# A change to a kernel

A Trainium2 kernel in raw Bass. Each change is traced through the code before it is run; then its result is given, and at the end why.

## The inputs

The reference program's inputs, by name, type and shape:

~~~text
x: float32 [2, 1024, 256]
ctx_1024: float32 [2, 77, 256]
mask_BxS2_bk0: bool [2, 77]
g_xattn: float32 [1]
g_ffn: float32 [1]
L0_xattn_W: float32 [256, 256]
L0_xattn_b: float32 [256]
L0_ffn_w_router: float32 [256, 8]
L0_ffn_fc1_w: float32 [8, 256, 512]
L0_ffn_fc2_w: float32 [8, 256, 256]
L0_ffn_gate_w: float32 [256, 512]
L0_ffn_up_w: float32 [256, 512]
L0_ffn_down_w: float32 [512, 256]
~~~

## The kernel

This version passes the check below. Parts that the changes do not touch are left out, as marked.

~~~python
import concourse.bass as bass
from concourse import mybir
from contextlib import ExitStack
F32 = mybir.dt.float32
F32R = mybir.dt.float32r
BF16 = mybir.dt.bfloat16
I32 = mybir.dt.int32
U8 = mybir.dt.uint8
ALU = mybir.AluOpType
ACT = mybir.ActivationFunctionType
X = mybir.AxisListType.X
P = 128
B, S, D = 2, 1024, 256
J = 77
E, I = 8, 256
F = 512
TOK = B * S
NT = TOK // P
TB = S // P
NG = 8
GT = NT // NG
GN = GT * P
K = D // P
# ... lines 24 to 26 left out
ST = SN // P
UNITS = NS * FC
REGION = TOK + P
PAD_ROW = E * REGION
ROW = D + 4
N_TILES = (2 * TOK + E * (P - 1)) // P
NOWHERE = 1.0e6
BIG = 1.0e30
EPS = 1e-5
SCH = 6
WCH = 3 * E
CHUNKS = SCH + WCH
# ... lines 39 to 46 stand in the diff
    parts = nc.dram_tensor("parts", [2 * TOK, D], F32).ap()
    x_v = x.rearrange("b (p t) d -> b p t d", t=TB)
    out_v = out.rearrange("b (p t) d -> b p t d", t=TB)
    parts_v = parts.rearrange("(k b p t) d -> k b p t d", k=2, b=B, t=TB)
    with ExitStack() as ctx:
        here = [16640]
        def at_byte(name, shape, dt, byte):
            return nc.alloc_sbuf_tensor_at(name, shape, dt, offset=byte)
        def sb(name, shape, dt=F32):
            n = 1
            for d in shape[1:]:
                n *= d
            n *= 2 if dt is BF16 else 1 if dt is U8 else 4
            h = at_byte(name, shape, dt, here[0])
            here[0] += (n + 31) // 32 * 32
            return h
        def sem(name):
            return ctx.enter_context(nc.semaphore(name))
# ... lines 65 to 73 left out
        hrows = sb("hrows", [P, NT, ROW])
# ... lines 75 to 86 left out
        xp = [at_byte(f"xp{i}", [P, K, GN], F32, a1 + 8192 + 2048 * i) for i in range(2)]
        wt = at_byte("wt", [P, K, D], F32, a1 + 12288)
        y_sb_ = at_byte("y_ctx", [J, B, D], F32, a1 + 14336)
        yT = at_byte("yT", [P, K, B * J], F32, a1 + 16384)
        yp = at_byte("yp", [P, K, B * J], F32, a1 + 17664)
        a2 = a1 + 18944
        s_in = [at_byte(f"s_in{i}", [P, GT, J], F32, a2 + 640 * i) for i in range(2)]
        eT = [at_byte(f"eT{i}", [J, GN], F32, a2 + 1280 + 1024 * i) for i in range(2)]
# ... lines 95 to 106 stand in the diff
        m_xt_lo = at_byte("m_xt_lo", [P, 2, D], F32R, ht_hi_at + 2048)
        y_out = at_byte("y_out", [P, SLOTS, D], F32, ht_hi_at + 4096)
        low_buf = at_byte("low_buf", [P, NT, D], F32, sw_at)
        high_buf = at_byte("high_buf", [P, NT, D], F32, ht_lo_at)
        ident = sb("ident", [P, P])
        ones = sb("ones", [P, P], BF16)
        before = sb("before", [P, P], BF16)
# ... lines 114 to 118 left out
        tgh = sb("tgh", [P, 2])
# ... lines 120 to 133 left out
        s_inv = sb("s_inv", [P, NT])
        s_coef = sb("s_coef", [P, NT])
        pick = sb("pick", [P, NT, E], BF16)
        mx = sb("mx", [P, 2, NT])
        idx = sb("idx", [P, 2, NT])
# ... lines 139 to 146 stand in the diff
        e9 = sb("e9", [P, E + 1])
        down3 = sb("down3", [P, SLOTS])
        cnt = sb("cnt", [P, E])
        cnti = sb("cnti", [P, 3, E], I32)
        cum = sb("cum", [P, 5, E])
# ... lines 152 to 163 left out
        assert here[0] <= 229376, here[0]
        bank = [ctx.enter_context(nc.psum_tensor(f"bank{i}", [P, 512], F32)) for i in range(8)]
        GU = ((bank[0], bank[1]), (bank[2], bank[3]))
        BD = (bank[4], bank[7])
        BP = (bank[1], bank[7])
# ... lines 169 to 175 stand in the diff
        s = {n: sem(n) for n in names}
        x_in = [sem(f"x_in{g}") for g in range(NG)]
        small_in, wt_in, yT_in, y_in, mask_in = (sem(n) for n in ("small_in", "wt_in", "yT_in", "y_in", "mask_in"))
        chunk_in = [sem(f"chunk_in{i}") for i in range(CHUNKS // 2)]
        tile_in = [sem(f"tile_in{i}") for i in range(SLOTS)]
# ... lines 181 to 183 left out
        def after(eng, name, value):
            if not (isinstance(value, int) and value <= 0):
                eng.wait_ge(s[name], value)
# ... lines 187 to 189 left out
        def bc_mid(ap, n):
            return ap.unsqueeze(1).broadcast_to([ap.shape[0], n, ap.shape[1]])
        def bc_last(ap, n):
            return ap.unsqueeze(2).broadcast_to([ap.shape[0], ap.shape[1], n])
        def at(t3, i):
            return t3[:, bass.ds(i, 1), :].rearrange("p a d -> p (a d)")
        def batch_of(g):
            return g // (NG // B)
        def chunk_bufs(i):
            c = ORDER[i]
            raw_, hi_, lo_ = (sw_raw, sw_hi, sw_lo) if c < SCH else (ew_raw, ew_hi, ew_lo)
# ... lines 201 to 209 stand in the diff
            eng.tensor_tensor(out=lo_, in0=raw_, in1=hi_.bitcast(F32), op=ALU.subtract)\
                .then_inc(s["chunk_lp" if by_pool(i) else "chunk_lv"], 1)
        block = ctx.enter_context(nc.Block())
        @block.sync
        def _(sp):
            def load_x(g):
                b, t = g // (NG // B), GT * (g % (NG // B))
# ... lines 217 to 224 stand in the diff
                c = ORDER[i]
                to = sw_raw[:, c:c + 2, :] if c < SCH else ew_raw[:, c - SCH:c - SCH + 2, :]
                sp.dma_start(to, chunks[c:c + 2].rearrange("c p n -> p c n")).then_inc(chunk_in[i // 2], 16)
            after(sp, "const_r", 6)
            sp.dma_start(rows[PAD_ROW:PAD_ROW + P, :], pad_rows[:]).then_inc(s["pads"], 16)
            after(sp, "tb", 2)
            for e in range(E):
                c = sp.value_load(cnti[0:1, 0, e:e + 1], min_val=0, max_val=TOK)
                sp.dma_start(rows[bass.ds(c + e * REGION, P), :], pad_rows[:]).then_inc(s["pads"], 16)
            after(sp, "pads", 16 * (E + 1))
            after(sp, "scattered", 16 * 2 * NT)
            after(sp, "tiles_known", 3)
            def load_tile(t, p):
# ... lines 238 to 240 left out
                sp.dma_start(hrows[:, p, :], rows[bass.ds(off, P), :]).then_inc(tile_in[p], 16)
# ... lines 242 to 249 left out
            for part, landed, buf in ((0, low_in, low_buf), (1, high_in, high_buf)):
# ... lines 251 to 253 left out
                for p in range(SLOTS):
                    sp.wait_ge(part_out[p], n[p])
# ... lines 256 to 263 left out
        def _(pool):
# ... lines 265 to 278 left out
            def rstd_first(g0, g1):
                pool.wait_ge(s["mean1"], g1)
                rstd("1", slice(GT * g0, GT * g1), ve1, mv1, nm1, rs1).then_inc(s["rstd1"], g1 - g0)
            def norm_first(g):
                after(pool, "rstd1", g + 1)
                after(pool, "xt_ps", g - 1)
                for j in range(GT):
                    i = GT * g + j
                    pool.tensor_scalar(xn[g % 2][:, j, :], acc[:, i, :], nm1[:, i:i + 1], rs1[:, i:i + 1],
                                       ALU.add, ALU.mult).then_inc(s["xn_ready"], 1)
            def rstd_second(g):
                pool.wait_ge(s["mean2"], g + 1)
                sl = slice(GT * g, GT * g + GT)
                rstd("2", sl, ve2, mv2, nm2, rs2).then_inc(s["pow2"], 1)
                pool.wait_ge(s["pow2"], g + 1)
                pool.tensor_tensor(out=nb2[:, sl], in0=nm2[:, sl], in1=rs2[:, sl], op=ALU.mult).then_inc(s["rstd2"], 1)
# ... lines 295 to 297 left out
            pool.memset(ones[:], 1.0).then_inc(s["const_c"], 1)
# ... lines 299 to 304 left out
                                                 (down3, -1, SLOTS, SLOTS - 1, 0)):
                pool.iota(t_[:], pattern=[[step_, n_]], base=base_, channel_multiplier=by_row,
                          allow_small_or_imprecise_dtypes=True).then_inc(s["const_c"], 1)
            pool.iota(hrows[:, :, D].rearrange("p (b t) -> p b t", b=B), pattern=[[S, B], [1, TB]], base=0,
                      channel_multiplier=TB, allow_small_or_imprecise_dtypes=True).then_inc(s["const_r"], 1)
# ... lines 310 to 317 stand in the diff
                    norm_first(t + 1)
# ... lines 319 to 339 stand in the diff
                pool.indirect_dma_start(
                    out=parts, out_offset=bass.IndirectOffsetOnAxis(ap=dst[p][:, 0:1], axis=0),
                    in_=y_out[:, p, :], in_offset=None, bounds_check=2 * TOK - 1, oob_is_err=False,
                ).then_inc(part_out[p], 16)
# ... lines 344 to 349 left out
        def _(a):
# ... lines 351 to 355 left out
            def cut_hi(i):
                a.wait_ge(chunk_in[i // 2], 16)
                if i == IN_A:
                    after(a, "mt_ps", NG)
                if i == CHUNKS - 4:
                    after(a, "tiles_known", 3)
                hi(chunk_bufs(i)[1], chunk_bufs(i)[0], "chunk_h")
            a.wait_ge(small_in, 16)
            a.activation(tg[:], sm[:, 0:2], ACT.Tanh).then_inc(s["tanh_g"], 1)
            hi(wr[:, :, 0:E], wr_raw, "wr_h")
            def context_relu():
                after(a, "yp_ps", 1)
                for o in range(K):
                    a.activation(yp[:, o, :], bank[7][:, o * B * J:(o + 1) * B * J], ACT.Relu, bias=bcol[:, o:o + 1])\
                        .then_inc(s["yp_r"], 1)
            def copy_xt(g):
                after(a, "xt_ps", g + 1)
                after(a, "xp_ps", K * (g - 1))
                hi(xt[g % 2][:], bank[0][:], "xt")
            def project_relu(g):
                after(a, "sc_ps", g - 1)
                for o in range(K):
                    after(a, "xp_ps", K * g + o + 1)
                    a.activation(xp[g % 2][:, o, :], BP[o][:, 0:GN], ACT.Relu, bias=bcol[:, o:o + 1])\
                        .then_inc(s["xp"], 1)
            def softmax_exp(g):
                after(a, "sc_max", g + 1)
                for j in range(GT):
                    i = GT * g + j
                    a.activation(s_in[g % 2][:, j, :], s_in[g % 2][:, j, :], ACT.Exp, bias=s_max[:, i:i + 1],
                                 accum_out=s_sum[:, i:i + 1]).then_inc(s["sc_exp"], 1)
            def copy_eT(g):
                after(a, "eT_ps", g + 1)
                after(a, "mt_ps", g - 1)
                hi(eT[g % 2][:], bank[3][0:J, 0:GN], "eT")
            def norm_second(g):
                after(a, "rstd2", g + 1)
                for j in range(GT):
                    i = GT * g + j
                    a.activation(hrows[:, i, 0:D], acc[:, i, :], ACT.Identity, bias=nb2[:, i:i + 1],
                                 scale=rs2[:, i:i + 1]).then_inc(s["h_ready"], 1)
            def turn_h(g):
                after(a, "hT_ps", g + 1)
                hi(ht_hi[:, :, g * GN:(g + 1) * GN], bank[5][:].rearrange("p (k n) -> p k n", k=K), "ht_h")
            def silu(n):
                after(a, "gate_ps", n + 1)
                after(a, "act_l", n - 1)
                a.activation(act[:, n % 2, :], GU[n % 2][0][:], ACT.Silu).then_inc(s["sil"], 1)
            def silu_hi(n):
# ... lines 405 to 449 stand in the diff
                hi(m_xt_hi[:, p, :], M_X[p][:, 0:D], "xT_h")
            def m_silu(t, p):
                after(a, "h1_ps", t + 1)
                after(a, "aT_ps", t - 1)
# ... lines 454 to 496 left out
        def _(v):
            TT, TS, STT = v.tensor_tensor, v.tensor_scalar, v.scalar_tensor_tensor
            def lo(out_, in_, hi_, name):
                return TT(out_, in_, hi_.bitcast(F32), ALU.subtract).then_inc(s[name], 1)
            def stats_first(g):
# ... lines 502 to 505 left out
                for j in range(GT):
                    ins = v.bn_aggr(mv1[:, GT * g + j, :], st1[:, GT * g + j, :])
                ins.then_inc(s["mean1"], 1)
            def softmax_in(g):
                after(v, "sc_ps", g + 1)
                after(v, "eT_ps", g - 1)
                TT(s_in[g % 2][:], bank[2][:, 0:GT * J].rearrange("p (t j) -> p t j", t=GT),
                   bc_mid(mbias[:, batch_of(g), :], GT), ALU.add).then_inc(s["sc_in"], 1)
                after(v, "sc_in", g + 1)
                v.tensor_reduce(s_max[:, GT * g:GT * g + GT], s_in[g % 2][:], X, ALU.max, negate=True)\
                    .then_inc(s["sc_max"], 1)
            def softmax_out(g):
                sl = slice(GT * g, GT * g + GT)
                after(v, "sc_exp", GT * (g + 1))
                v.reciprocal(s_inv[:, sl], s_sum[:, sl]).then_inc(s["s_inv"], 1)
                after(v, "s_inv", g + 1)
                TS(s_coef[:, sl], s_inv[:, sl], tg[:, 0:1], None, ALU.mult).then_inc(s["coef"], 1)
            def residual(g):
                after(v, "mt_ps", g + 1)
                after(v, "coef", g + 1)
                for j in range(GT):
                    i = GT * g + j
                    STT(out=acc[:, i, :], in0=bank[4][:, j * D:j * D + D], scalar=s_coef[:, i:i + 1], in1=acc[:, i, :],
                        op0=ALU.mult, op1=ALU.add).then_inc(s["resid"], 1)
            def stats_second(g):
                for j in range(GT):
                    after(v, "resid", GT * g + j + 1)
                    v.bn_stats(st2[:, GT * g + j, :], acc[:, GT * g + j, :]).then_inc(s["stats2"], 1)
                after(v, "stats2", GT * g + GT)
                for j in range(GT):
                    ins = v.bn_aggr(mv2[:, GT * g + j, :], st2[:, GT * g + j, :])
                ins.then_inc(s["mean2"], 1)
            def turn_h(g):
                after(v, "ht_h", g + 1)
                sl = slice(g * GN, (g + 1) * GN)
                lo(ht_lo[:, :, sl], bank[5][:].rearrange("p (k n) -> p k n", k=K), ht_hi[:, :, sl], "ht_l")
            def product(n):
                after(v, "sil", n + 1)
                after(v, "up_ps", n + 1)
                TT(act[:, n % 2, :], act[:, n % 2, :], GU[n % 2][1][:], ALU.mult).then_inc(s["prod"], 1)
            def product_lo(n):
                after(v, "act_h", n + 1)
                after(v, "dn_ps", n - 1)
                lo(act_lo[:, n % 2, :], act[:, n % 2, :], act_hi[:, n % 2, :], "act_l")
            def add_down(g):
                after(v, "dn_ps", FC * g + FC)
                for j in range(ST):
                    i = ST * g + j
                    STT(out=acc[:, i, :], in0=BD[j // 2][:, (j % 2) * D:(j % 2) * D + D], scalar=tg[:, 1:2],
                        in1=acc[:, i, :], op0=ALU.mult, op1=ALU.add).then_inc(s["dn_added"], 1)
            stats_first(0)
            stats_first(1)
            v.wait_ge(mask_in, 16)
            TS(mbias[:], mrow[:], -BIG, None, ALU.mult).then_inc(s["mask_b"], 1)
            after(v, "wr_h", 1)
            lo(wr[:, :, E:2 * E], wr_raw, wr[:, :, 0:E], "wr_l")
# ... lines 562 to 646 stand in the diff
            then(TS(cnti[:, 1, :], cnt[:], float(P - 1), None, ALU.add), "tb")
            then(TS(cnti[:, 2, :], cnti[:, 1, :], 7, None, ALU.arith_shift_right), "tb")
            then(v.tensor_copy(cum[:, 0, :], cnti[:, 2, :]), "tb")
            product(6)
            for i, d in enumerate((1, 2, 4)):
                v.tensor_copy(cum[:, i + 1, 0:d], cum[:, i, 0:d]).then_inc(s["tb"], 1)
                n["tb"] += 1
                then(TT(cum[:, i + 1, d:E], cum[:, i, d:E], cum[:, i, 0:E - d], ALU.add), "tb")
            for k in range(2):
                TS(turns_f[:, k, :], down3[:], cum[:, 3, E - 2 + k:E - 1 + k], None, ALU.add).then_inc(s["tb"], 1)
            n["tb"] += 2
            product_lo(6)
            v.wait_ge(s["tb"], n["tb"])
            then(v.tensor_copy(turns_i[:], turns_f[:]), "tb")
            TS(turns_n[:], turns_i[:], 2, 4, ALU.arith_shift_right, ALU.logical_shift_left).then_inc(s["tiles_known"], 1)
            then(TT(cmp9[:, :, 0:E], bc_mid(cum[:, 3, :], N_TILES), bc_last(tix[:], E), ALU.is_le), "tb")
            then(v.tensor_reduce(t_exp[:], cmp9[:, :, 0:E], X, ALU.add), "tb")
            TS(t_w[:], t_exp[:], float(E - 1), None, ALU.min).then_inc(s["tiles_known"], 1)
# ... lines 665 to 667 left out
            v.memset(cmp9b[:, :, E], float(PAD_ROW)).then_inc(s["tb"], 1)
            n["tb"] += 1
            then(STT(out=cmp9b[:, :, 0:E], in0=bc_last(tix[:], E), scalar=float(P), in1=bc_mid(cum[:, 2, :], N_TILES),
                     op0=ALU.mult, op1=ALU.add), "tb")
            product_lo(7)
            then(TT(cmp9[:], bc_mid(e9[:], N_TILES), bc_last(t_exp[:], E + 1), ALU.is_equal), "tb")
# ... lines 674 to 686 stand in the diff
            def m_dst(t, i, turns):
                v.wait_ge(tile_in[i], 16 * turns)
                TS(dst_tmp[:, bass.ds(t, 1)], hrows[:, i, D + 1:D + 2], t_exp[:, bass.ds(t, 1)], float(TOK),
                   ALU.not_equal, ALU.mult).then_inc(s["dst_t"], 1)
                after(v, "dst_t", t + 1)
                TT(dstf[:, bass.ds(t, 1)], dst_tmp[:, bass.ds(t, 1)], hrows[:, i, D:D + 1], ALU.add)\
                    .then_inc(s["dst_f"], 1)
                STT(out=w_t[:, bass.ds(t, 1)], in0=dst_tmp[:, bass.ds(t, 1)], scalar=hrows[:, i, D + 3:D + 4],
                    in1=hrows[:, i, D + 2:D + 3], op0=ALU.mult, op1=ALU.add).then_inc(s["w_f"], 1)
            def m_index(t, i, turns):
# ... lines 697 to 699 left out
                v.tensor_copy(dst[i][:], dstf[:, bass.ds(t, 1)]).then_inc(s["dst_i"], 1)
            def m_prod(t, p):
                after(v, "m_sil", t + 1)
                TT(act[:, p, 0:I], act[:, p, 0:I], M_H[p][:, I:2 * I], ALU.mult).then_inc(s["m_prod"], 1)
# ... lines 704 to 739 left out
            for g in range(NS):
                sl = slice(ST * g, ST * g + ST)
                v.wait_ge(low_in[g], 16)
                TT(acc[:, sl, :], acc[:, sl, :], low_buf[:, sl, :], ALU.add).then_inc(s["low_added"], 1)
            for g in range(NS):
                sl = slice(ST * g, ST * g + ST)
# ... lines 746 to 749 left out
        def _(pe):
            both = lambda h, l, *ix: (h[ix], l[ix])
            full_ = slice(None)
            def mm3(ps, lhs, rhs, n, first=True, last=True, lone=True):
                i, total, ins = 0, 3 * n, None
                for k in range(n):
                    (lh, ll), (rh, rl) = lhs(k), rhs(k)
                    for a, b in ((lh, rh), (lh, rl), (ll, rh)):
                        ins = pe.matmul(ps, a, b, start=first and i == 0, stop=last and i == total - 1,
                                        skip_group_check=not lone)
# ... lines 760 to 763 left out
            for o in range(K):
                for k in range(K):
                    ins = pe.matmul(bank[7][:, o * B * J:(o + 1) * B * J], wt[:, k, o * P:o * P + P], yT[:, k, :],
# ... lines 767 to 769 left out
            def turn_x(g):
                after(pe, "xn_ready", GT * (g + 1))
                after(pe, "xt", g)
                for k in range(K):
                    for j in range(GT):
                        ins = pe.transpose(bank[0][:, k * GN + j * P:k * GN + j * P + P],
                                           xn[g % 2][:, j, k * P:(k + 1) * P], ident[:])
                ins.then_inc(s["xt_ps"], 1)
            def project(g):
                after(pe, "xt", g + 1)
                after(pe, "xp", K * g)
                for o in range(K):
                    for k in range(K):
                        ins = pe.matmul(BP[o][:, 0:GN], wt[:, k, o * P:o * P + P], xt[g % 2][:, k, :],
                                        start=k == 0, stop=k == K - 1)
                    ins.then_inc(s["xp_ps"], 1)
            def scores(g):
                after(pe, "xp", K * (g + 1))
                after(pe, "sc_in", g)
                b = batch_of(g)
                for j in range(GT):
                    for k in range(K):
                        ins = pe.matmul(bank[2][:, j * J:(j + 1) * J], xp[g % 2][:, k, j * P:j * P + P],
                                        yp[:, k, b * J:(b + 1) * J], start=k == 0, stop=k == K - 1)
                ins.then_inc(s["sc_ps"], 1)
            def turn_e(g):
                after(pe, "sc_exp", GT * (g + 1))
                after(pe, "eT", g)
                for j in range(GT):
                    ins = pe.transpose(bank[3][0:J, j * P:(j + 1) * P], s_in[g % 2][:, j, :], ident[:])
                ins.then_inc(s["eT_ps"], 1)
            def matched(g):
                after(pe, "eT", g + 1)
                after(pe, "resid", GT * g)
                b = batch_of(g)
                for j in range(GT):
                    ins = pe.matmul(bank[4][:, j * D:j * D + D], eT[g % 2][:, j * P:j * P + P], y_sb_[:, b, :],
                                    start=True, stop=True)
                ins.then_inc(s["mt_ps"], 1)
            def turn_h(g):
                after(pe, "h_ready", GT * (g + 1))
                after(pe, "ht_l", g)
                for k in range(K):
                    for j in range(GT):
                        ins = pe.transpose(bank[5][:, k * GN + j * P:k * GN + j * P + P],
                                           hrows[:, GT * g + j, k * P:(k + 1) * P], ident[:])
                ins.then_inc(s["hT_ps"], 1)
            def router(g):
                after(pe, "ht_l", g + 1)
                for j in range(GT):
                    i = GT * g + j
                    at_ = i * 2 * E
                    for k in range(K):
                        pe.matmul(bank[6][:, at_:at_ + 2 * E], ht_hi[:, k, i * P:(i + 1) * P], wr[:, k, :],
                                  start=k == 0, stop=False, skip_group_check=True)
# ... lines 825 to 839 stand in the diff
                after(pe, "ht_l", (SN // GN) * (g + 1))
                after(pe, "chunk_lp", 2)
                after(pe, "chunk_lv", 2)
                after(pe, "prod", n - 1)
                for ps, c, name in ((GU[n % 2][0], 0, "gate_ps"), (GU[n % 2][1], 2, "up_ps")):
                    mm3(ps[:], lambda k: both(sw_hi, sw_lo, full_, c + k, slice(f * P, f * P + P)),
                        lambda k: both(ht_hi, ht_lo, full_, k, slice(g * SN, (g + 1) * SN)), K).then_inc(s[name], 1)
            def down(n):
                g, f = n // FC, n % FC
                after(pe, "chunk_lp", SCH // 2)
                after(pe, "chunk_lv", SCH // 2)
                after(pe, "act_l", n + 1)
                if f == 0:
                    after(pe, "dn_added", ST * g)
                for j in range(ST):
                    ins = mm3(BD[j // 2][:, (j % 2) * D:(j % 2) * D + D],
                              lambda k: both(act_hi, act_lo, full_, n % 2, slice(j * P, j * P + P)),
# ... lines 857 to 898 stand in the diff
                for k in range(K):
                    ins = pe.transpose(M_X[p][:, k * P:(k + 1) * P], hrows[:, i, k * P:(k + 1) * P], ident[:])
                ins.then_inc(s["xT_ps"], 1)
            def expert_of(t):
                return nc.values_load(t_w[0:1, bass.ds(t, 1)], engines=(mybir.EngineType.PE,), min_val=0,
# ... lines 904 to 911 left out
            def m_turn_a(t, p):
                after(pe, "m_prod", t + 1)
                after(pe, "aT_l", t - 1)
                for k in range(K):
                    ins = pe.transpose(M_A[p][:, k * P:(k + 1) * P], act[:, p, k * P:(k + 1) * P], ident[:])
                ins.then_inc(s["aT_ps"], 1)
            def m_down(t, p, e):
                after(pe, "aT_l", t + 1)
                after(pe, "y_sb", t - 1)
                mm3(M_Y[p][:, 0:D], lambda k: both(act_hi, act_lo, full_, p, slice(k * P, k * P + P)),
                    lambda k: weights(e, 2, k * D, k * D + D), K).then_inc(s["y2_ps"], 1)
# ... lines 923 to 930 left out
            after(pe, "tiles_known", 3)
# ... lines 932 to 957 left out
            t0 = SLOTS * turns_ + 4
# ... lines 959 to 962 left out
def kernel(**inputs):
# ... lines 964 to 975 left out
    down = lambda a: a.reshape(-1, 2, P, D).transpose(0, 2, 1, 3).reshape(-1, P, 512)
# ... lines 977 to 994 left out
~~~

## The check

Each version is built for the chip and then run in the instruction-level simulator with its race detector on. The run must end, and the outputs must be finite and agree with the reference within bounds. A version can fail by a data race, a semaphore race, a deadlock, NaN or inf, wrong values, a read of memory that it has not written, or a refusal by the build. The simulator fills memory that was never written with NaN and refuses most reads of bytes that still belong to an earlier tile. The race detector takes semaphore waits and drains, with what follows from them, as order. Queue order serves between TensorE's matmuls and transposes, except in the row-tile case below; on another engine it does not order a compute instruction's write after an earlier compute instruction's read, whatever the distance. It also counts as data races, when nothing orders them, two engines on one PSUM bank and 32-partition quadrant, reads included; two matmuls from different row tiles of one tiling mode into one bank and quadrant; and two Pool instructions in which different Q7 cores both read or both write the same 16 partitions, the cores being counted from each operand's start partition. A wait on an engine's compute instruction covers its earlier compute instructions. Most reads of SBUF or PSUM bytes last written under another tensor's name are refused, padding included.

## Change 1, to the kernel above

~~~diff
--- before.py
+++ after.py
@@ -39,8 +39,10 @@
 SLOTS = 4
 UNROLL = 6
 SMALL = 2 + K + K * E
-IN_A = 14
-BY_POOL = 22
+NH = 2
+HT = NT // NH
+IN_A = 8
+BY_POOL = 21
 ORDER = list(range(SCH + 8)) + list(range(SCH + 12, CHUNKS)) + list(range(SCH + 8, SCH + 12))
 def build(nc, x, ctx_t, ctx_in, mask, small, W_t, chunks, out):
     rows = nc.dram_tensor("rows", [PAD_ROW + P, ROW], F32).ap()
@@ -95,12 +97,12 @@
         mbias = at_byte("mbias", [P, B, J], F32, a2 + 3328)
         mrow = at_byte("mrow", [P, B, J], U8, a2 + 3968)
         a3 = ew_hi_at + 8 * 2048
-        lgl = at_byte("lgl", [P, NT, E], F32, a3)
-        lg = at_byte("lg", [P, NT, E], F32, a3 + 512)
-        qa = at_byte("qa", [P, NT, E], F32, a3 + 1024)
-        oh = at_byte("oh", [P, 2, NT, E], F32, a3 + 1536)
-        place = at_byte("place", [P, NT, E], F32, a3 + 2560)
-        q = at_byte("q", [P, 2, NT, E], F32, a3 + 3072)
+        lgx = at_byte("lgx", [P, HT, 2 * E], F32, a3)
+        lg = at_byte("lg", [P, HT, E], F32, a3 + 512)
+        qa = at_byte("qa", [P, HT, E], F32, a3 + 768)
+        oh = at_byte("oh", [P, 2, HT, E], F32, a3 + 1024)
+        place = at_byte("place", [P, HT, E], F32, a3 + 1536)
+        q = at_byte("q", [P, 2, HT, E], F32, a3 + 1792)
         cmp9 = at_byte("cmp9", [P, N_TILES, E + 1], F32, a3 + 4096)
         cmp9b = at_byte("cmp9b", [P, N_TILES, E + 1], F32, a3 + 4096 + 1408)
         m_xt_hi = at_byte("m_xt_hi", [P, 2, D], F32R, ht_hi_at)
@@ -139,8 +141,8 @@
         i_low = sb("i_low", [P, NT])
         low_first = sb("low_first", [P, NT])
         wsm = sb("wsm", [P, 4, NT])
-        slotf = sb("slotf", [P, 2, NT])
-        slot = sb("slot", [P, 2, NT], I32)
+        slotf = sb("slotf", [P, 2, HT])
+        slot = sb("slot", [P, NH, 2, HT], I32)
         e_m8 = sb("e_m8", [P, E])
         e_reg = sb("e_reg", [P, E])
         tix = sb("tix", [P, N_TILES])
@@ -169,7 +171,7 @@
         M_H, M_Y, M_A, M_X = (bank[0], bank[1]), (bank[4], bank[7]), (bank[2], bank[3]), (bank[5], bank[6])
         names = """const_i const_c const_r const_m stats1 mean1 pre1 rstd1 xn_ready yp_ps yp_r tanh_g tg_half mask_b wr_h wr_l
             xt_ps xt xp_ps xp sc_ps sc_in sc_max sc_exp eT_ps eT mt_ps s_inv coef resid stats2 mean2 pre2 pow2 rstd2 h_ready
-            hT_ps ht_h ht_l lg_ps rt picked rank_ps wts w_tanh fields slots scattered pads tb tiles_known
+            hT_ps ht_h ht_l lg_ps lg_read rt picked rank_ps placed wts w_sign w_tanh fields slots scattered pads tb tiles_known
             chunk_h chunk_lp chunk_lv gate_ps up_ps sil prod act_h act_l dn_ps dn_added
             xT_ps xT_h xT_l h1_ps m_sil m_prod aT_ps aT_h aT_l y2_ps y_sb dst_t dst_f w_f dst_i passed
             low_added done outs""".split()
@@ -201,9 +203,9 @@
             c = c if c < SCH else c - SCH
             return raw_[:, c, :], hi_[:, c, :], lo_[:, c, :]
         def by_pool(i):
-            return i % 2 == 0 if i < IN_A else i < BY_POOL
+            return i < IN_A or i >= BY_POOL
         def chunks_at(slot_):
-            return 1 if 1 <= slot_ <= NG else 2 if NG < slot_ else 0
+            return 1 if 1 <= slot_ <= NG else 0
         def cut_lo(eng, i):
             after(eng, "chunk_h", i + 1)
             raw_, hi_, lo_ = chunk_bufs(i)
@@ -217,8 +219,9 @@
                 sp.dma_start(acc[:, GT * g:GT * g + GT, :], x_v[b, :, t:t + GT, :]).then_inc(x_in[g], 16)
             load_x(0)
             sp.dma_start(sm[:], small).then_inc(small_in, 16)
+            sp.dma_start(mrow[:], mask).then_inc(mask_in, 16)
             load_x(1)
-            sp.dma_start(mrow[:], mask).then_inc(mask_in, 16)
+            sp.wait_ge(x_in[0], 16)
             for g in range(2, NG):
                 load_x(g)
             for i in range(0, CHUNKS, 2):
@@ -310,8 +313,44 @@
             pool.memset(pad_rows[:, 0:D], 0.0).then_inc(s["const_r"], 1)
             pool.memset(pad_rows[:, D:D + 1], NOWHERE).then_inc(s["const_r"], 1)
             pool.memset(pad_rows[:, D + 1:ROW], 0.0).then_inc(s["const_r"], 3)
+            def weigh(h):
+                sl = slice(HT * h, HT * h + HT)
+                after(pool, "picked", h + 1)
+                pool.tensor_tensor(out=low_first[:, sl], in0=idx[:, 0, sl], in1=idx[:, 1, sl], op=ALU.subtract)\
+                    .then_inc(s["wts"], 1)
+                pool.tensor_tensor(out=wsm[:, 1, sl], in0=mx[:, 0, sl], in1=mx[:, 1, sl], op=ALU.subtract)\
+                    .then_inc(s["wts"], 1)
+                pool.wait_ge(s["wts"], 6 * h + 2)
+                pool.tensor_scalar(i_low[:, sl], low_first[:, sl], 0.0, float(E), ALU.min, ALU.add).then_inc(s["wts"], 1)
+                pool.tensor_scalar(wsm[:, 0, sl], low_first[:, sl], 0.0, 2.0, ALU.is_lt, ALU.mult).then_inc(s["wts"], 1)
+                pool.wait_ge(s["wts"], 6 * h + 4)
+                pool.tensor_tensor(out=hrows[:, sl, D + 1], in0=i_low[:, sl], in1=idx[:, 1, sl], op=ALU.add)\
+                    .then_inc(s["fields"], 1)
+                pool.tensor_scalar(wsm[:, 0, sl], wsm[:, 0, sl], -1.0, None, ALU.add).then_inc(s["wts"], 1)
+                pool.wait_ge(s["wts"], 6 * h + 5)
+                pool.tensor_tensor(out=wsm[:, 2, sl], in0=wsm[:, 0, sl], in1=wsm[:, 1, sl], op=ALU.mult)\
+                    .then_inc(s["wts"], 1)
+            def weight_fields(h):
+                sl = slice(HT * h, HT * h + HT)
+                after(pool, "tg_half", 2)
+                after(pool, "w_tanh", h + 1)
+                pool.tensor_scalar(hrows[:, sl, D + 2], wsm[:, 3, sl], tgh[:, 0:1], tgh[:, 0:1], ALU.mult, ALU.add)\
+                    .then_inc(s["fields"], 1)
+                pool.tensor_scalar(hrows[:, sl, D + 3], wsm[:, 3, sl], tgh[:, 1:2], None, ALU.mult)\
+                    .then_inc(s["fields"], 1)
+            def scatter(h):
+                after(pool, "h_ready", HT * (h + 1))
+                after(pool, "fields", 3 * (h + 1))
+                after(pool, "const_r", 6)
+                after(pool, "slots", h + 1)
+                for n in range(2 * HT):
+                    k, i = n % 2, n // 2
+                    pool.indirect_dma_start(
+                        out=rows, out_offset=bass.IndirectOffsetOnAxis(ap=slot[:, h, k, i:i + 1], axis=0),
+                        in_=hrows[:, HT * h + i, :], in_offset=None, bounds_check=PAD_ROW - 1, oob_is_err=False,
+                    ).then_inc(s["scattered"], 16)
             done = 0
-            for t in range(NG + 4):
+            for t in range(NG + 2):
                 if t in (1, 2, 3):
                     rstd_first(2 * t, 2 * t + 2)
                 if 2 <= t + 1 < NG:
@@ -319,21 +358,16 @@
                 if 0 <= t - 2 < NG:
                     rstd_second(t - 2)
                 for i in range(done, done + chunks_at(t)):
-                    if by_pool(i):
-                        cut_lo(pool, i)
+                    cut_lo(pool, i)
                 done += chunks_at(t)
-            for i in range(IN_A, BY_POOL):
+            weigh(0)
+            weight_fields(0)
+            scatter(0)
+            weigh(1)
+            weight_fields(1)
+            scatter(1)
+            for i in range(BY_POOL, CHUNKS):
                 cut_lo(pool, i)
-            after(pool, "h_ready", 2 * NG)
-            after(pool, "fields", 3)
-            after(pool, "const_r", 6)
-            after(pool, "slots", 1)
-            for n in range(2 * NT):
-                k, i = n % 2, n // 2
-                pool.indirect_dma_start(
-                    out=rows, out_offset=bass.IndirectOffsetOnAxis(ap=slot[:, k, i:i + 1], axis=0),
-                    in_=hrows[:, i, :], in_offset=None, bounds_check=PAD_ROW - 1, oob_is_err=False,
-                ).then_inc(s["scattered"], 16)
             def scatter_part(t, p):
                 after(pool, "y_sb", t + 1)
                 apart(pool, "dst_i", t + 1)
@@ -405,45 +439,52 @@
                 after(a, "prod", n + 1)
                 after(a, "dn_ps", n - 1)
                 hi(act_hi[:, n % 2, :], act[:, n % 2, :], "act_h")
+            def weight_tanh(h):
+                sl = slice(HT * h, HT * h + HT)
+                after(a, "wts", 6 * (h + 1))
+                a.activation(wsm[:, 3, sl], wsm[:, 2, sl], ACT.Tanh, scale=0.5).then_inc(s["w_tanh"], 1)
             done = 0
-            for t in range(NG + 4):
-                if t < NG:
-                    copy_xt(t)
+            for t in range(NG):
+                copy_xt(t)
                 if t == 0:
                     context_relu()
-                if 0 <= t - 3 < NG:
+                if 0 <= t - 3:
                     norm_second(t - 3)
-                if 0 <= t - 1 < NG:
+                if 0 <= t - 1:
                     softmax_exp(t - 1)
-                if t == NG:
-                    silu(0)
-                if t == NG + 1:
-                    silu(1)
-                    silu_hi(0)
-                if t == NG + 2:
-                    silu(2)
-                    silu_hi(1)
-                if t == NG + 3:
-                    silu_hi(2)
-                if t < NG:
-                    project_relu(t)
-                if 0 <= t - 1 < NG:
+                project_relu(t)
+                if 0 <= t - 1:
                     copy_eT(t - 1)
-                if 0 <= t - 3 < NG:
+                if 0 <= t - 3:
                     turn_h(t - 3)
                 for i in range(done, done + chunks_at(t)):
                     cut_hi(i)
                 done += chunks_at(t)
+            norm_second(NG - 3)
+            turn_h(NG - 3)
+            softmax_exp(NG - 1)
+            silu(0)
+            copy_eT(NG - 1)
+            cut_hi(IN_A - 1)
+            norm_second(NG - 2)
+            turn_h(NG - 2)
+            silu(1)
+            silu_hi(0)
+            norm_second(NG - 1)
+            weight_tanh(0)
+            silu(2)
+            silu_hi(1)
+            turn_h(NG - 1)
+            silu_hi(2)
             i = IN_A
             for n in range(3, UNITS):
                 silu(n)
-                if n == 5:
-                    after(a, "wts", 3)
-                    a.activation(wsm[:, 3, :], wsm[:, 2, :], ACT.Tanh, scale=0.5).then_inc(s["w_tanh"], 1)
-                for i in range(i, min(CHUNKS, i + (3 if i < BY_POOL else 1))):
+                for i in range(i, min(i + 2, CHUNKS)):
                     cut_hi(i)
                 i = min(i + 1, CHUNKS)
                 silu_hi(n)
+                if n == 6:
+                    weight_tanh(1)
             def m_x(t, p):
                 after(a, "xT_ps", t + 1)
                 after(a, "h1_ps", t - 1)
@@ -562,85 +603,87 @@
             after(v, "tanh_g", 1)
             TS(tgh[:, 0:1], tg[:, 1:2], 0.5, None, ALU.mult).then_inc(s["tg_half"], 1)
             TS(tgh[:, 1:2], tg[:, 1:2], -1.0 / TOK, None, ALU.mult).then_inc(s["tg_half"], 1)
-            done = 0
-            for t in range(NG + 4):
-                if 0 <= t - 2 < NG:
+            n = {"rt": 0, "tb": 0}
+            def then(ins, name="rt"):
+                ins.then_inc(s[name], 1)
+                n[name] += 1
+                v.wait_ge(s[name], n[name])
+            def read_logits(h):
+                after(v, "lg_ps", (NG // NH) * (h + 1))
+                lp = bank[6][:, HT * h * 2 * E:HT * (h + 1) * 2 * E].rearrange("p (t e) -> p t e", e=2 * E)
+                v.tensor_copy(lgx[:], lp).then_inc(s["lg_read"], 1)
+            def top(h, k):
+                sl = slice(HT * h, HT * h + HT)
+                then(v.tensor_reduce(mx[:, k, sl], lg[:], X, ALU.max))
+                then(TT(qa[:], lg[:], bc_last(mx[:, k, sl], E), ALU.is_equal))
+                then(TT(qa[:], qa[:], bc_mid(e_m8[:], HT), ALU.mult))
+                then(v.tensor_reduce(idx[:, k, sl], qa[:], X, ALU.min))
+                then(TT(oh[:, k], bc_mid(e_m8[:], HT), bc_last(idx[:, k, sl], E), ALU.is_equal))
+            def first_choice(h):
+                after(v, "lg_read", h + 1)
+                then(TT(lg[:], lgx[:, :, 0:E], lgx[:, :, E:2 * E], ALU.add))
+                top(h, 0)
+            def second_choice(h):
+                sl = slice(HT * h, HT * h + HT)
+                then(STT(out=lg[:], in0=oh[:, 0], scalar=-BIG, in1=lg[:], op0=ALU.mult, op1=ALU.add))
+                top(h, 1)
+                TT(pick[:, sl, :], oh[:, 0], oh[:, 1], ALU.add).then_inc(s["picked"], 1)
+            def slots(h, ps):
+                after(v, "rank_ps", h + 1)
+                rk = ps[:, 0:HT * E].rearrange("p (t e) -> p t e", e=E)
+                TT(place[:], rk, bc_mid(e_reg[:], HT), ALU.add).then_inc(s["placed"], 1)
+                after(v, "placed", h + 1)
+                then(TT(q[:].rearrange("p k t e -> p k (t e)"), oh[:].rearrange("p k t e -> p k (t e)"),
+                        bc_mid(place[:].rearrange("p t e -> p (t e)"), 2), ALU.mult))
+                then(v.tensor_reduce(slotf[:], q[:], X, ALU.add))
+                v.tensor_copy(slot[:, h], slotf[:]).then_inc(s["slots"], 1)
+            for t in range(NG):
+                if 0 <= t - 2:
                     residual(t - 2)
                     stats_second(t - 2)
-                if 0 <= t - 1 < NG:
+                if 0 <= t - 1:
                     if t == 1:
                         after(v, "mask_b", 1)
                     softmax_in(t - 1)
                 if t in (0, 1, 2):
                     stats_first(2 * t + 2)
                     stats_first(2 * t + 3)
-                if t == NG + 1:
-                    product(0)
-                if t == NG + 2:
-                    product(1)
-                    product_lo(1)
-                    product(2)
-                if 0 <= t - 1 < NG:
+                if 0 <= t - 1:
                     softmax_out(t - 1)
-                if 0 <= t - 3 < NG:
+                if 0 <= t - 3:
                     turn_h(t - 3)
-                if t == NG + 1:
-                    product_lo(0)
-                if t == NG + 3:
-                    product_lo(2)
-                for i in range(done, done + chunks_at(t)):
-                    if not by_pool(i):
-                        cut_lo(v, i)
-                done += chunks_at(t)
-            n = {"rt": 0, "wts": 0, "tb": 0}
-            def then(ins, name="rt"):
-                ins.then_inc(s[name], 1)
-                n[name] += 1
-                v.wait_ge(s[name], n[name])
             after(v, "const_c", 7)
-            after(v, "lg_ps", NG)
-            lp = bank[6][:, 0:NT * 2 * E].rearrange("p (t e) -> p t e", e=2 * E)
-            then(v.tensor_copy(lgl[:], lp[:, :, E:2 * E]))
-            then(TT(lg[:], lp[:, :, 0:E], lgl[:], ALU.add))
-            def top(k):
-                then(v.tensor_reduce(mx[:, k, :], lg[:], X, ALU.max))
-                then(TT(qa[:], lg[:], bc_last(mx[:, k, :], E), ALU.is_equal))
-                then(TT(qa[:], qa[:], bc_mid(e_m8[:], NT), ALU.mult))
-                then(v.tensor_reduce(idx[:, k, :], qa[:], X, ALU.min))
-                then(TT(oh[:, k], bc_mid(e_m8[:], NT), bc_last(idx[:, k, :], E), ALU.is_equal))
-            top(0)
+            read_logits(0)
+            residual(NG - 2)
+            stats_second(NG - 2)
+            softmax_in(NG - 1)
+            turn_h(NG - 3)
+            first_choice(0)
+            second_choice(0)
+            softmax_out(NG - 1)
+            residual(NG - 1)
+            stats_second(NG - 1)
+            turn_h(NG - 2)
+            product(0)
+            product_lo(0)
+            slots(0, bank[7])
+            product(1)
+            product_lo(1)
+            turn_h(NG - 1)
+            product(2)
+            product_lo(2)
+            read_logits(1)
+            first_choice(1)
             product(3)
-            then(STT(out=lg[:], in0=oh[:, 0], scalar=-BIG, in1=lg[:], op0=ALU.mult, op1=ALU.add))
-            top(1)
-            TT(pick[:], oh[:, 0], oh[:, 1], ALU.add).then_inc(s["picked"], 1)
+            second_choice(1)
             product_lo(3)
-            TT(low_first[:], idx[:, 0, :], idx[:, 1, :], ALU.is_lt).then_inc(s["wts"], 1)
-            TT(wsm[:, 1, :], mx[:, 0, :], mx[:, 1, :], ALU.subtract).then_inc(s["wts"], 1)
-            TT(i_low[:], idx[:, 0, :], idx[:, 1, :], ALU.min).then_inc(s["rt"], 1)
-            n["rt"] += 1
             product(4)
-            v.wait_ge(s["wts"], 2)
-            TS(wsm[:, 0, :], low_first[:], 2.0, -1.0, ALU.mult, ALU.add).then_inc(s["rt"], 1)
-            n["rt"] += 1
-            v.wait_ge(s["rt"], n["rt"])
-            TT(wsm[:, 2, :], wsm[:, 0, :], wsm[:, 1, :], ALU.mult).then_inc(s["wts"], 1)
-            TS(hrows[:, :, D + 1], i_low[:], float(E), None, ALU.add).then_inc(s["fields"], 1)
             product_lo(4)
-            after(v, "rank_ps", 1)
-            rk = bank[5][:, 0:NT * E].rearrange("p (t e) -> p t e", e=E)
-            then(TT(place[:], rk, bc_mid(e_reg[:], NT), ALU.add))
-            v.tensor_copy(cnt[:], bank[5][:, NT * E:(NT + 1) * E]).then_inc(s["tb"], 1)
-            then(TT(q[:].rearrange("p k t e -> p k (t e)"), oh[:].rearrange("p k t e -> p k (t e)"),
-                    bc_mid(place[:].rearrange("p t e -> p (t e)"), 2), ALU.mult))
-            then(v.tensor_reduce(slotf[:], q[:], X, ALU.add))
-            v.tensor_copy(slot[:], slotf[:]).then_inc(s["slots"], 1)
-            after(v, "tg_half", 2)
+            add_down(0)
+            slots(1, bank[5])
+            v.tensor_copy(cnt[:], bank[5][:, HT * E:(HT + 1) * E]).then_inc(s["tb"], 1)
             product(5)
-            after(v, "w_tanh", 1)
-            TS(hrows[:, :, D + 2], wsm[:, 3, :], tgh[:, 0:1], tgh[:, 0:1], ALU.mult, ALU.add).then_inc(s["fields"], 1)
-            TS(hrows[:, :, D + 3], wsm[:, 3, :], tgh[:, 1:2], None, ALU.mult).then_inc(s["fields"], 1)
             product_lo(5)
-            add_down(0)
             n["tb"] = 1
             v.wait_ge(s["tb"], 1)
             then(v.tensor_copy(cnti[:, 0, :], cnt[:]), "tb")
@@ -674,13 +717,15 @@
             then(TT(cmp9b[:], cmp9b[:], cmp9[:], ALU.mult), "tb")
             then(v.tensor_reduce(t_offf[:], cmp9b[:], X, ALU.add), "tb")
             v.tensor_copy(t_off[:], t_offf[:]).then_inc(s["tiles_known"], 1)
+            i = IN_A
             for u in range(8, UNITS):
                 product(u)
                 product_lo(u)
                 if u % FC == 1:
                     add_down(u // FC - 1)
-                if BY_POOL + u - 8 < CHUNKS:
-                    cut_lo(v, BY_POOL + u - 8)
+                for i in range(i, min(i + 2, BY_POOL)):
+                    cut_lo(v, i)
+                i = min(i + 1, BY_POOL)
             def m_x(t, p):
                 after(v, "xT_h", t + 1)
                 lo(m_xt_lo[:, p, :], M_X[p][:, 0:D], m_xt_hi[:, p, :], "xT_l")
@@ -825,15 +870,18 @@
                         ins = pe.matmul(bank[6][:, at_:at_ + E], ht_lo[:, k, i * P:(i + 1) * P], wr[:, k, 0:E],
                                         start=False, stop=k == K - 1, skip_group_check=True)
                 ins.then_inc(s["lg_ps"], 1)
-            def rank():
-                after(pe, "picked", 1)
-                ps = bank[5]
-                pe.matmul(ps[:, 0:NT * E], before[:], pick[:].rearrange("p t e -> p (t e)"), start=True, stop=False,
-                          skip_group_check=True)
-                for j in range(NT):
-                    n = NT - j
-                    ins = pe.matmul(ps[:, (j + 1) * E:(NT + 1) * E].rearrange("p (t e) -> p t e", e=E), ones[:],
-                                    bc_mid(pick[:, j, :], n), start=False, stop=j == NT - 1, skip_group_check=True)
+            def rank(h, ps):
+                after(pe, "picked", h + 1)
+                last = h == NH - 1
+                here_ = HT * h
+                pe.matmul(ps[:, 0:HT * E], before[:], pick[:, here_:here_ + HT, :].rearrange("p t e -> p (t e)"),
+                          start=True, stop=False, skip_group_check=True)
+                for j in range(here_ + HT if last else HT - 1):
+                    t0 = max(0, j + 1 - here_)
+                    t1 = HT + 1 if last else HT
+                    ins = pe.matmul(ps[:, t0 * E:t1 * E].rearrange("p (t e) -> p t e", e=E), ones[:],
+                                    bc_mid(pick[:, j, :], t1 - t0), start=False, stop=t1 == t0 + 1,
+                                    skip_group_check=True)
                 ins.then_inc(s["rank_ps"], 1)
             def gate_up(n):
                 g, f = n // FC, n % FC
@@ -857,42 +905,51 @@
                               lambda k: both(sw_hi, sw_lo, full_, 4 + f // 2, slice((f % 2) * D, (f % 2) * D + D)),
                               1, first=f == 0 and j % 2 == 0, last=f == FC - 1, lone=False)
                 ins.then_inc(s["dn_ps"], 1)
-            for t in range(NG + 4):
-                if t < NG:
-                    turn_x(t)
+            for t in range(NG):
+                turn_x(t)
                 if t == 1:
                     pe.wait_ge(y_in, 16)
                 if t == 4:
                     after(pe, "wr_l", 1)
-                if 0 <= t - 1 < NG:
+                if 0 <= t - 1:
                     scores(t - 1)
                 if 0 <= t - 4:
                     router(t - 4)
-                if t < NG:
-                    if t == 0:
-                        after(pe, "yp_r", K)
-                    project(t)
-                if t == NG:
-                    after(pe, "xp", K * NG)
-                if t == NG + 1:
-                    after(pe, "eT", NG)
-                if NG <= t < NG + 3:
-                    gate_up(t - NG)
-                if 0 <= t - 1 < NG:
+                if t == 0:
+                    after(pe, "yp_r", K)
+                project(t)
+                if 0 <= t - 1:
                     turn_e(t - 1)
-                if 0 <= t - 3 < NG:
+                if 0 <= t - 3:
                     turn_h(t - 3)
-                if 0 <= t - 1 < NG:
+                if 0 <= t - 1:
                     matched(t - 1)
-                if t == NG + 2:
-                    after(pe, "resid", NT)
-                    down(0)
+            scores(NG - 1)
+            turn_h(NG - 3)
+            after(pe, "xp", K * NG)
+            gate_up(0)
+            after(pe, "lg_read", 1)
+            router(NG - 4)
+            turn_e(NG - 1)
+            router(NG - 3)
+            matched(NG - 1)
+            turn_h(NG - 2)
+            after(pe, "eT", NG)
+            gate_up(1)
             after(pe, "const_c", 2)
+            rank(0, bank[7])
+            router(NG - 2)
+            gate_up(2)
+            turn_h(NG - 1)
+            after(pe, "resid", NT)
+            after(pe, "placed", 1)
+            down(0)
+            router(NG - 1)
             for n in range(3, UNITS):
                 gate_up(n)
                 down(n - 2)
-                if n == 4:
-                    rank()
+                if n == 5:
+                    rank(1, bank[5])
             def m_turn_x(t, p, i, turns):
                 pe.wait_ge(tile_in[i], 16 * turns)
                 after(pe, "xT_l", t - 1)
~~~

### Trace

1. The hunks in order.
   - Constants: `NH = 2`, `HT = NT // NH` = 8, `IN_A` 14→8, `BY_POOL` 22→21.
   - Scratch at `a3`: `lgl` becomes `lgx`, `lg` is halved at its old offset, and the half-size `qa`, `oh`, `place`, `q` get new offsets.
   - `slotf` is halved; `slot` becomes `[P, NH, 2, HT]`.
   - Names: `lg_read`, `placed` and `w_sign` are added.
   - `by_pool` becomes `i < IN_A or i >= BY_POOL`; `chunks_at` gives 1 for slots 1 to 8, else 0.
   - Sync: the `mask` load moves earlier, and `sp.wait_ge(x_in[0], 16)` is added.
   - Pool: `weigh`, `weight_fields` and `scatter` per half; chunks 0 to 7, then `BY_POOL` onward.
   - ACT: the tail is unrolled by hand, with `weight_tanh` and two-chunk look-ahead.
   - DVE: routing per half; the in-loop `cut_lo` is removed; chunks `IN_A` to `BY_POOL - 1` are cut in the `u` loop.
   - PE: `rank(h, ps)` in banks 7 and 5; the tail is unrolled by hand, with `lg_read` and `placed` waits.

2. Sizes. NT = 2048/128 = 16, GT = 2, GN = 256, HT = 8. At `a3`, `lgx` is 8·16·4 = 512 B (0 to 512), `lg` 256 (to 768), `qa` 256 (to 1024), `oh` 512 (to 1536), `place` 256 (to 1792) and `q` 512 (to 2304). `cmp9` begins at 4096. No overlap. `slot` keeps its 128 bytes and `slotf` shrinks, so the space sum does not grow.

3. Sync. `sp.wait_ge(x_in[0], 16)` follows `load_x(0)`, which is issued earlier on the same queue. It depends on no engine, so it closes.

4. Chunk schedule on ACT and Pool. `chunks_at(t)` is 1 for t = 1..8. ACT loops t = 0..7 and cuts chunks 0 to 6, then `cut_hi(IN_A - 1)` cuts 7. Pool loops t = 0..9 and cuts 0 to 7, the one at t = 8 being chunk 7. Those are the six `sw` chunks and two `ew` chunks. `chunk_h` counts agree with `after(eng, "chunk_h", i + 1)`.

5. Which semaphores do those low parts raise? `cut_lo` ends in `.then_inc(s["chunk_lp" if by_pool(i) else "chunk_lv"], 1)`. In the old code, i < 14 alternated: chunks 0, 2, 4 gave `chunk_lp` and 1, 3, 5 gave `chunk_lv`. In the new code `by_pool(i)` is true for all i < 8. Chunks 0 to 5 therefore raise `chunk_lp` to 6 and `chunk_lv` stays at 0. The first chunk for which `by_pool` is false is i = 8.

6. Who waits on them? The diff's `gate_up` context shows only its first lines. The unchanged lines that follow are `after(pe, "chunk_lp", 2)` and `after(pe, "chunk_lv", 2)`. `down` has `after(pe, "chunk_lp", SCH // 2)` and `after(pe, "chunk_lv", SCH // 2)`, three each. No hunk touches these waits. Question: can `chunk_lv` reach 2 before `gate_up(0)` needs it?

7. DVE's only remaining `cut_lo(v, i)` is in `for u in range(8, UNITS)`, after `product(u)` and `product_lo(u)`. The old loop's `if not by_pool(i): cut_lo(v, i)` is deleted. At u = 8 it would cut chunks 8 and 9. Before that DVE must pass `product(0)`, which has `after(v, "sil", 1)` and `after(v, "up_ps", 1)`. `up_ps` is raised by `gate_up(0)`. `sil` comes from ACT's `silu(0)`, which waits for `gate_ps` 1, also from `gate_up(0)`.

8. The cycle: PE in `gate_up(0)` waits for `chunk_lv` ≥ 2; DVE raises `chunk_lv` only after `product(8)`; DVE cannot pass `product(0)` without `gate_up(0)`. DVE in fact stops sooner. `softmax_out(NG - 1)` needs `sc_exp` 16 from ACT's `softmax_exp(7)`, which precedes `silu(0)` and can run. `residual(NG - 1)` then needs `mt_ps` 8 from `matched(7)`, which PE issues after `gate_up(0)`. DVE stands there with `chunk_lv` at 0. ACT stands at `silu(0)`, and Pool at chunk 7, waiting for `chunk_h` 8. No printed line raises `chunk_lv` otherwise, and the only printed maker of its increment is `cut_lo`.

9. Could a race be reported before PE gets there? PE's path is slots 0 to 7, `scores(7)`, `turn_h(5)`, then `gate_up(0)`. In the loop, `router(0..3)` raise `lg_ps` to 4. `read_logits(0)` waits for `(NG // NH) * 1` = 4 and reads bank 6. The next writer of bank 6 is `router(4)`, behind `after(pe, "lg_read", 1)`. No bank conflict there.

10. `scores(7)` writes bank 2 after `sc_in` 7, raised by `softmax_in(6)` in DVE's slot 7. `turn_h(5)` on PE waits for `h_ready` 12 and `ht_l` 5. ACT's `norm_second(5)` precedes `turn_h(5)` and `softmax_exp(7)`, and DVE's `turn_h(4)` is in slot 7. All of these are reachable, so the earlier part does not stop or conflict.

11. `first_choice(0)` and `second_choice(0)` touch the scratch at `a3` with a `then` wait after each dependent step, and `lgx` is read behind `lg_read`. Pool's `weigh(0)` comes after its chunk 7 cut, so it never starts in this version.

12. Remaining places, briefly. `lgx` is rewritten by `read_logits(1)` after DVE waited on the addition that read it. `rank(0, bank[7])` is released by `placed` 1 before `down(0)` writes bank 7. `weigh` keeps `wts` at 6 per half: two differences, two scalars, one scalar, one product, with thresholds 6h+2, 6h+4, 6h+5 and ACT's 6(h+1). `fields` is 3 per half. `rank(1, bank[5])` follows all of PE's `turn_h` issues, and the `picked` increment comes after DVE's last `turn_h` read of bank 5. `w_sign` has no printed use. None of this is reached ahead of the stall.

13. Weighing. The split of the first chunks moved entirely to Pool, while PE still asks for two low parts from DVE. The stall holds on every schedule and comes at the first `gate_up`; the accesses before it are ordered. The forecast is a deadlock at `after(pe, "chunk_lv", 2)`.

Verdict before the run: it deadlocks (chance of passing: 3 in 100).

### Result

The version deadlocked.

~~~text
DeadlockException: Deadlock detected!
simulate(): machine quiescent with 42 timeline(s) still parked — deadlock:
  core 0 I-1123: parked on SemWait { wait: SyncWait { sync_type: semaphore, id: 157, ant_name: Some("gate_ps"), wait_mode: sem_ge_imm, wait_value: Some(1), wait_reg: None }, receive_overhead_ns: 8 }
  core 0 I-1768: parked on SemWait { wait: SyncWait { sync_type: semaphore, id: 126, ant_name: Some("mt_ps"), wait_mode: sem_ge_imm, wait_value: Some(8), wait_reg: None }, receive_overhead_ns: 11 }
  core 0 I-178: parked on SemWait { wait: SyncWait { sync_type: semaphore, id: 152, ant_name: Some("tb"), wait_mode: sem_ge_imm, wait_value: Some(2), wait_reg: None }, receive_overhead_ns: 0 }
  core 0 I-2610: parked on SemWait { wait: SyncWait { sync_type: semaphore, id: 156, ant_name: Some("chunk_lv"), wait_mode: sem_ge_imm, wait_value: Some(2), wait_reg: None }, receive_overhead_ns: 29 }
[cut]
~~~

## Trying a fix

Steps 5 to 8 found it: I-2610 is `gate_up(0)` on `chunk_lv` 2; `gate_ps` 1 and `mt_ps` 8 follow from it. `gate_up` needs four low parts and `down` six, all Pool's now, so both should count `chunk_lp`. The message is cut.

~~~diff
--- before.py
+++ after.py
@@ -887,6 +887,5 @@
                 g, f = n // FC, n % FC
                 after(pe, "ht_l", (SN // GN) * (g + 1))
-                after(pe, "chunk_lp", 2)
-                after(pe, "chunk_lv", 2)
+                after(pe, "chunk_lp", 4)
                 after(pe, "prod", n - 1)
                 for ps, c, name in ((GU[n % 2][0], 0, "gate_ps"), (GU[n % 2][1], 2, "up_ps")):
@@ -895,6 +894,5 @@
             def down(n):
                 g, f = n // FC, n % FC
-                after(pe, "chunk_lp", SCH // 2)
-                after(pe, "chunk_lv", SCH // 2)
+                after(pe, "chunk_lp", SCH)
                 after(pe, "act_l", n + 1)
                 if f == 0:
~~~

Pool cuts chunks 0 to 5 in order without waiting for DVE, so counts 4 and 6 cover every shared weight that `gate_up` and `down` read. The totals become 17 for `chunk_lp` and 13 for `chunk_lv`, formerly 15 each; a left-out wait for the expert weights likely rests on them and could stall if fixed at 15. The hand-unrolled tail and halved routing are ordered as printed, so passing is more likely than not. Chance of passing: 70 in 100.

The patched version passed the check.

The run confirms the cause: the patched version passes in the simulator (it was not run on a chip). The patch cures the fault and gives up nothing of the change. "without waiting for DVE" is false: Pool's `rstd_first` and `rstd_second`, ahead of some of these cuts, wait for `mean1` up to 8 and `mean2` up to 5, counts that DVE reaches without needing `gate_up`. The stall on a fixed 15 was a guess at left-out lines and did not occur.

## Why change 1 failed

A wait whose only supply lies behind itself stalls on every schedule; the lines above decide this case. The passing kernel was protected by its split: chunks 0, 2, 4 went to Pool and 1, 3, 5 to DVE, giving three on each semaphore.

A chip would hang too: the Trainium skill on debugging hangs names unsatisfiable semaphore waits as a cause (not run).

The trace in hindsight. Steps 5 to 8 decided it, and they hold. Step 8's correction, that DVE stops at `residual(NG - 1)` rather than `product(0)`, is borne out by the message; Pool's stop at `chunk_h` 8 is not in its uncut part. Step 9's claim that no race comes first is borne out by the result. Of step 11, `first_choice(0)` and `second_choice(0)` come before DVE's stop; `weigh(0)` and the places in step 12 lie behind the stall. The patched version, which leaves all of them unchanged, supports them in the simulator. Step 8 spoke only of printed lines on what raises `chunk_lv`; that no left-out line raised it to 2 is shown by the message.

To carry over. When a change moves work between engines that raise separate semaphores, recount every wait on each of those semaphores, including waits in lines the diff leaves alone, and check that the remaining increments do not lie behind the wait itself.
